# A change to a kernel

A Trainium2 kernel in Tile for eight cores. Each change is traced through the code before it is run; then its result is given, and at the end why.

## The reference

~~~python
import numpy as np
import jax
import jax.numpy as jnp
def _softmax(x, axis=-1):
    return jax.nn.softmax(x, axis=axis)
def _gelu(x):
    return jax.nn.gelu(x, approximate=True)
def _silu(x):
    return jax.nn.silu(x)
def _sigmoid(x):
    return jax.nn.sigmoid(x)
def _layernorm(x, axis=-1, eps=1e-5):
    m = jnp.mean(x, axis=axis, keepdims=True)
    v = jnp.var(x, axis=axis, keepdims=True)
    return (x - m) / jnp.sqrt(v + eps)
def _scatter_add(tgt, idx, src, axis=0):
    return tgt.at[idx].add(src)
def _segment_sum(src, seg, n):
    return jax.ops.segment_sum(src, seg, n)
kernel_name = 'mk_conv_seq_d2_conv_nchw512_da11cf'
def setup_float32(seed: int = 0):
    np.random.seed(seed)
    _w = jnp.asarray
    def _rec_inputs():
        import jax
        import jax.numpy as jnp
        _gk = jax.random.key(0)
        x = -0.0002928 + 1 * jax.random.normal(jax.random.fold_in(_gk, 1), (8, 512, 32, 32), jnp.float32)
        return x
    x = _rec_inputs()
    def _L0_conv_setup():
        import jax, jax.numpy as jnp
        import numpy as np
        import math
        C = 512
        NUM_HEADS = 8
        HEAD_DIM = C // NUM_HEADS
        GROUPS = 8
        EPS = 1e-05
        key = jax.random.key(0)
        ks = jax.random.split(key, 7)
        B, H, W = (8, 32, 32)
        x = jax.random.normal(ks[0], (B, C, H, W), dtype=jnp.float32)
        gn_scale = jax.random.normal(ks[1], (C,), dtype=jnp.float32) * 0.02 + 1.0
        gn_bias = jax.random.normal(ks[2], (C,), dtype=jnp.float32) * 0.02
        qkv_w = jax.random.normal(ks[3], (3 * C, C), dtype=jnp.float32) / math.sqrt(C)
        qkv_b = jax.random.normal(ks[4], (3 * C,), dtype=jnp.float32) * 0.02
        proj_w = jax.random.normal(ks[5], (C, C), dtype=jnp.float32) / math.sqrt(C)
        proj_b = jax.random.normal(ks[6], (C,), dtype=jnp.float32) * 0.02
        return {'x': x, 'gn_scale': gn_scale, 'gn_bias': gn_bias, 'qkv_w': qkv_w, 'qkv_b': qkv_b, 'proj_w': proj_w, 'proj_b': proj_b}
    _L0_conv_all = _L0_conv_setup()
    _L0_conv_in = {k: v for k, v in _L0_conv_all.items() if k in ('gn_scale', 'gn_bias', 'qkv_w', 'qkv_b', 'proj_w', 'proj_b', )}
    del _L0_conv_all
    def _L1_conv_setup():
        import jax, jax.numpy as jnp
        import numpy as np
        NUM_HEADS = 8
        NUM_GROUPS = 32
        EPS = 1e-05
        key = jax.random.key(0)
        ks = jax.random.split(key, 7)
        B, C, H, W = (8, 512, 32, 32)
        x = jax.random.normal(ks[0], (B, C, H, W), dtype=jnp.float32)
        gn_w = jnp.ones((C,), dtype=jnp.float32)
        gn_b = jnp.zeros((C,), dtype=jnp.float32)
        qkv_w = jax.random.normal(ks[1], (3 * C, C), dtype=jnp.float32) * (1.0 / np.sqrt(C))
        qkv_b = jnp.zeros((3 * C,), dtype=jnp.float32)
        proj_w = jax.random.normal(ks[2], (C, C), dtype=jnp.float32) * (1.0 / np.sqrt(C))
        proj_b = jnp.zeros((C,), dtype=jnp.float32)
        return {'x': x, 'gn_w': gn_w, 'gn_b': gn_b, 'qkv_w': qkv_w, 'qkv_b': qkv_b, 'proj_w': proj_w, 'proj_b': proj_b}
    _L1_conv_all = _L1_conv_setup()
    _L1_conv_in = {k: v for k, v in _L1_conv_all.items() if k in ('gn_w', 'gn_b', 'qkv_w', 'qkv_b', 'proj_w', 'proj_b', )}
    del _L1_conv_all
    return {
        "x": x,
        "L0_conv_gn_scale": _L0_conv_in["gn_scale"],
        "L0_conv_gn_bias": _L0_conv_in["gn_bias"],
        "L0_conv_qkv_w": _L0_conv_in["qkv_w"],
        "L0_conv_qkv_b": _L0_conv_in["qkv_b"],
        "L0_conv_proj_w": _L0_conv_in["proj_w"],
        "L0_conv_proj_b": _L0_conv_in["proj_b"],
        "L1_conv_gn_w": _L1_conv_in["gn_w"],
        "L1_conv_gn_b": _L1_conv_in["gn_b"],
        "L1_conv_qkv_w": _L1_conv_in["qkv_w"],
        "L1_conv_qkv_b": _L1_conv_in["qkv_b"],
        "L1_conv_proj_w": _L1_conv_in["proj_w"],
        "L1_conv_proj_b": _L1_conv_in["proj_b"],
    }
def reference_float32(x, L0_conv_gn_scale, L0_conv_gn_bias, L0_conv_qkv_w, L0_conv_qkv_b, L0_conv_proj_w, L0_conv_proj_b, L1_conv_gn_w, L1_conv_gn_b, L1_conv_qkv_w, L1_conv_qkv_b, L1_conv_proj_w, L1_conv_proj_b):
    import jax
    import jax.numpy as jnp
    def _L0_conv_ref(x, gn_scale, gn_bias, qkv_w, qkv_b, proj_w, proj_b):
        import jax, jax.numpy as jnp
        import numpy as np
        import math
        C = 512
        NUM_HEADS = 8
        HEAD_DIM = C // NUM_HEADS
        GROUPS = 8
        EPS = 1e-05
        B, C_, H, W = x.shape
        N = H * W
        residual = x
        xg = x.reshape(B, GROUPS, C_ // GROUPS * H * W)
        mean = xg.mean(axis=-1, keepdims=True)
        var = xg.var(axis=-1, keepdims=True)
        xn = ((xg - mean) * jax.lax.rsqrt(var + EPS)).reshape(B, C_, H, W)
        xn = xn * gn_scale[None, :, None, None] + gn_bias[None, :, None, None]
        xt = xn.reshape(B, C_, N)
        qkv = jnp.einsum('oc,bcn->bon', qkv_w, xt) + qkv_b[None, :, None]
        q, k, v = jnp.split(qkv, 3, axis=1)
        q = q.reshape(B, NUM_HEADS, HEAD_DIM, N)
        k = k.reshape(B, NUM_HEADS, HEAD_DIM, N)
        v = v.reshape(B, NUM_HEADS, HEAD_DIM, N)
        scale = 1.0 / math.sqrt(HEAD_DIM)
        attn = jnp.einsum('bhdi,bhdj->bhij', q, k) * scale
        attn = jax.nn.softmax(attn, axis=-1)
        out = jnp.einsum('bhij,bhdj->bhdi', attn, v)
        out = out.reshape(B, C_, N)
        out = jnp.einsum('oc,bcn->bon', proj_w, out) + proj_b[None, :, None]
        return out.reshape(B, C_, H, W) + residual
    def _L1_conv_ref(x, gn_w, gn_b, qkv_w, qkv_b, proj_w, proj_b):
        import jax, jax.numpy as jnp
        import numpy as np
        NUM_HEADS = 8
        NUM_GROUPS = 32
        EPS = 1e-05
        B, C, H, W = x.shape
        G = NUM_GROUPS
        hd = C // NUM_HEADS
        scale = hd ** (-0.5)
        xg = x.reshape(B, G, C // G, H, W)
        mean = xg.mean(axis=(2, 3, 4), keepdims=True)
        var = xg.var(axis=(2, 3, 4), keepdims=True)
        xn = ((xg - mean) * jax.lax.rsqrt(var + EPS)).reshape(B, C, H, W)
        xn = xn * gn_w[None, :, None, None] + gn_b[None, :, None, None]
        qkv = jnp.einsum('bchw,oc->bohw', xn, qkv_w) + qkv_b[None, :, None, None]
        qkv = qkv.reshape(B, 3, NUM_HEADS, hd, H * W).transpose(1, 0, 2, 4, 3)
        q, k, v = (qkv[0], qkv[1], qkv[2])
        attn = jax.nn.softmax(jnp.einsum('bhqd,bhkd->bhqk', q, k) * scale, axis=-1)
        out = jnp.einsum('bhqk,bhkd->bhqd', attn, v)
        out = out.transpose(0, 1, 3, 2).reshape(B, C, H, W)
        out = jnp.einsum('bchw,oc->bohw', out, proj_w) + proj_b[None, :, None, None]
        return out + x
    def _gn(v, G=32, eps=1e-5):
        B_, C_, H_, W_ = v.shape
        g = v.reshape(B_, G, C_ // G, H_, W_)
        m = jnp.mean(g, axis=(2, 3, 4), keepdims=True)
        s = jnp.var(g, axis=(2, 3, 4), keepdims=True)
        return ((g - m) / jnp.sqrt(s + eps)).reshape(v.shape)
    def _ln_c(v, eps=1e-6):
        m = jnp.mean(v, axis=1, keepdims=True)
        s = jnp.var(v, axis=1, keepdims=True)
        return (v - m) / jnp.sqrt(s + eps)
    def _ln_t(v, eps=1e-5):
        m = jnp.mean(v, axis=-1, keepdims=True)
        s = jnp.var(v, axis=-1, keepdims=True)
        return (v - m) / jnp.sqrt(s + eps)
    def _to_tokens(v):
        B_, C_, H_, W_ = v.shape
        return v.reshape(B_, C_, H_ * W_).transpose(0, 2, 1)
    def _from_tokens(t, like):
        B_, C_, H_, W_ = like.shape
        return t.transpose(0, 2, 1).reshape(B_, C_, H_, W_)
    x = _L0_conv_ref(x, L0_conv_gn_scale, L0_conv_gn_bias, L0_conv_qkv_w, L0_conv_qkv_b, L0_conv_proj_w, L0_conv_proj_b)
    x = _L1_conv_ref(x, L1_conv_gn_w, L1_conv_gn_b, L1_conv_qkv_w, L1_conv_qkv_b, L1_conv_proj_w, L1_conv_proj_b)
    return x
def setup_inputs():
    return {k: jnp.asarray(v).astype(jnp.bfloat16) for k, v in setup_float32(0).items()}
def reference(**inputs):
    out = reference_float32(**{k: v.astype(jnp.float32) for k, v in inputs.items()})
    return jax.tree.map(lambda v: v.astype(jnp.bfloat16), out)
~~~

## The kernel

This version passes the check below.

~~~python
from concourse import bass, mybir
from concourse.libnrt import get_dma_mask_from_physical, logical_to_physical_core_id
from concourse.masks import make_identity
F32 = mybir.dt.float32
BF = mybir.dt.bfloat16
ACT = mybir.ActivationFunctionType
ALU = mybir.AluOpType
ET = mybir.EngineType
GROUPS8 = [list(range(8))]
def input_shard_spec():
    return {"x": (("core_a", "core_b", "hbm"), None, None, None)}
def kernel(tc, ins, outs):
    nc = tc.nc
    out = outs[0]
    lay = [
        dict(g=ins["L0_conv_gn_scale"], b=ins["L0_conv_gn_bias"], qw=ins["L0_conv_qkv_w"], qb=ins["L0_conv_qkv_b"],
             pw=ins["L0_conv_proj_w"], pb=ins["L0_conv_proj_b"], gs=64),
        dict(g=ins["L1_conv_gn_w"], b=ins["L1_conv_gn_b"], qw=ins["L1_conv_qkv_w"], qb=ins["L1_conv_qkv_b"],
             pw=ins["L1_conv_proj_w"], pb=ins["L1_conv_proj_b"], gs=16),
    ]
    x_in = ins["x"].rearrange("b (t p) h w -> (b t) p (h w)", p=128)
    ov = out.rearrange("b (t p) h w -> p b t (h w)", p=128)
    with (
        tc.sbuf_pool(name="const", bufs=1) as cp,
        tc.sbuf_pool(name="work", bufs=2) as wp,
        tc.psum_pool(name="ps", bufs=2) as ps,
        tc.psum_pool(name="pav", bufs=1) as pav,
        tc.psum_pool(name="pmm", bufs=3) as pmm,
        tc.manual_schedule(engines={ET.PE, ET.Activation, ET.Pool, ET.SP}),
    ):
        xs = [cp.tile([128, 1024], BF, name=f"x{t}") for t in range(4)]
        vrow = [cp.tile([24, 128], BF, name=f"vrow{l}") for l in range(2)]
        def vload(l):
            for k, off, n in (("g", 0, 4), ("b", 4, 4), ("qb", 12, 12), ("pb", 8, 4)):
                nc.gpsimd.dma_start(out=vrow[l][off:off + n, :], in_=lay[l][k].rearrange("(n p) -> n p", p=128))
        wq = [cp.tile([128, 4, 1536], BF, name=f"wq{l}") for l in range(2)]
        wpj = [cp.tile([128, 4, 512], BF, name=f"wp{l}") for l in range(2)]
        def wload(l, r0, n):
            nc.sync.dma_start_transpose(out=wq[l][:, :, r0:r0 + n], in_=lay[l]["qw"][r0:r0 + n, :])
        for t in range(4):
            (nc.sync if t % 2 == 0 else nc.scalar).dma_start(out=xs[t][:], in_=x_in[t])
        vload(0)
        wload(0, 512, 128)
        wload(0, 0, 128)
        wload(0, 1024, 256)
        wload(0, 640, 384)
        wload(0, 128, 384)
        wload(0, 1280, 256)
        nc.sync.dma_start_transpose(out=wpj[0][:], in_=lay[0]["pw"][:, :])
        wload(1, 512, 512)
        wload(1, 0, 512)
        wload(1, 1024, 512)
        nc.sync.dma_start_transpose(out=wpj[1][:], in_=lay[1]["pw"][:, :])
        wz = cp.tile([128, 256], BF, name="wz")
        nc.vector.memset(wz[:], 0.0)
        mh = cp.tile([128, 4], F32, name="mh")
        nc.vector.memset(mh[:], -0.5)
        c8 = cp.tile([128, 4, 2], F32, name="c8")
        nc.vector.memset(c8[:], 0.0)
        nc.vector.memset(c8[:, :, 1:2], 1e-5)
        ident = cp.tile([128, 128], BF, name="ident")
        make_identity(nc, ident[:])
        gm = []
        for l in range(2):
            gs = lay[l]["gs"]
            m = cp.tile([128, 128], F32, name=f"gm{l}")
            nc.gpsimd.memset(m[:], 1.0 / gs)
            mv = m[:].rearrange("p (g s) -> p g s", s=gs)
            nc.gpsimd.affine_select(out=mv, in_=mv, pattern=[[-gs, 128 // gs], [0, gs]], compare_op=ALU.is_ge, fill=0.0,
                                    base=0, channel_multiplier=1)
            nc.gpsimd.affine_select(out=mv, in_=mv, pattern=[[gs, 128 // gs], [0, gs]], compare_op=ALU.is_ge, fill=0.0,
                                    base=gs - 1, channel_multiplier=-1)
            gm.append(m)
        gms = cp.tile([128, 128], F32, name="gms")
        nc.vector.tensor_scalar(out=gms[:], in0=gm[1][:], scalar1=1.0 / 1024, scalar2=None, op0=ALU.mult)
        vtl = [cp.tile([128, 8, 65], BF, name=f"v{j}") for j in range(8)]
        for j in range(8):
            nc.gpsimd.memset(vtl[j][:, :, 64:65], 1.0)
        vload(1)
        vec = [cp.tile([128, 24], F32, name=f"vec{l}") for l in range(2)]
        vecb = [cp.tile([128, 24], BF, name=f"vecb{l}") for l in range(2)]
        def vec_setup(l):
            tpv = pmm.tile([128, 24], BF, tag="mm", name=f"tpv{l}")
            nc.tensor.transpose(out=tpv[:], in_=vrow[l][:], identity=ident[0:24, 0:24])
            nc.vector.tensor_copy(vec[l][:], tpv[:])
            nc.vector.tensor_copy(vecb[l][:], vec[l][:])
        def warm(k, pool=pmm, tag="mm"):
            w = pool.tile([128, 256], F32, tag=tag, name="warm")
            for _ in range(k):
                nc.tensor.matmul(w[:], lhsT=wz[:, 0:128], rhs=wz[:], start=True, stop=True)
        xn = [cp.tile([128, 1024], BF, name=f"xn{t}") for t in range(4)]
        qt = [cp.tile([128, 1024], BF, name=f"q{p}") for p in range(4)]
        kt = [cp.tile([128, 1024], BF, name=f"k{p}") for p in range(4)]
        at = [cp.tile([128, 1024], BF, name=f"at{p}") for p in range(4)]
        y0 = [cp.tile([128, 1024], BF, name=f"y{t}") for t in range(4)]
        pieces = [(0, 512, (0, 1)), (0, 512, (2, 3)), (512, 256, (0, 1, 2, 3)), (768, 256, (0, 1)), (768, 256, (2, 3))]
        yo = [cp.tile([128, len(o), n], BF, name=f"yo{k}") for k, (i, n, o) in enumerate(pieces)]
        rv = [cp.tile([128, 8, len(o), n], BF, name=f"rv{k}") for k, (i, n, o) in enumerate(pieces)]
        piece_of = {(i + d, o): (k, os.index(o), d) for k, (i, n, os) in enumerate(pieces) for o in os for d in range(0, n, 256)}
        rcs = cp.tile([128, 2, 64], F32, name="rcs")
        flg = cp.tile([2, 8], F32, name="flg")
        flr = cp.tile([2, 8, 8], F32, name="flr")
        ones = cp.tile([128, 2], F32, name="ones")
        nc.vector.memset(ones[:], 1.0)
        sA = [cp.tile([128, 4, 2], F32, name=f"sA{l}") for l in range(2)]
        st1 = cp.tile([128, 4, 2, 6], F32, name="st1")
        sL = cp.tile([128, 4, 2], F32, name="sL")
        def stats_dve(src, n, dst, f=1.0):
            st = wp.tile([128, max(n // 512, 1), 6], F32, tag="st", bufs=4)
            for h in range(max(n // 512, 1)):
                nc.vector.bn_stats(out=st[:, h, :], in_=src[:, h * 512:min(n, (h + 1) * 512)])
            nc.vector.bn_aggr(out=dst, in_=st[:])
            nc.vector.scalar_tensor_tensor(out=dst[:, 1:2], in0=dst[:, 0:1], scalar=dst[:, 0:1], in1=dst[:, 1:2],
                                           op0=ALU.mult, op1=ALU.add)
        def gn_finish(l, pg, src):
            gam, bet = vec[l][:, 0:4], vec[l][:, 4:8]
            g8 = wp.tile([128, 4, 2], F32, tag="g8")
            nc.vector.tensor_tensor(out=g8[:], in0=pg, in1=c8[:], op=ALU.add)
            ve = wp.tile([128, 4], F32, tag="ve")
            nc.vector.tensor_tensor(out=ve[:], in0=g8[:, :, 0], in1=g8[:, :, 0], op=ALU.mult)
            nc.vector.tensor_tensor(out=ve[:], in0=g8[:, :, 1], in1=ve[:], op=ALU.subtract)
            rs = wp.tile([128, 4], F32, tag="rs")
            nc.gpsimd.tensor_tensor(out=rs[:], in0=ve[:], in1=mh[:], op=ALU.pow)
            a4 = wp.tile([128, 4], F32, tag="a4")
            b4 = wp.tile([128, 4], F32, tag="b4")
            nc.vector.tensor_tensor(out=a4[:], in0=rs[:], in1=gam, op=ALU.mult)
            nc.vector.tensor_tensor(out=b4[:], in0=g8[:, :, 0], in1=a4[:], op=ALU.mult)
            nc.vector.tensor_tensor(out=b4[:], in0=bet, in1=b4[:], op=ALU.subtract)
            for t in range(4):
                nc.vector.tensor_scalar(out=xn[t][:, 0:512], in0=src[t][:, 0:512], scalar1=a4[:, t:t + 1],
                                        scalar2=b4[:, t:t + 1], op0=ALU.mult, op1=ALU.add)
            for t in range(2, 4):
                nc.vector.tensor_scalar(out=xn[t][:, 512:1024], in0=src[t][:, 512:1024], scalar1=a4[:, t:t + 1],
                                        scalar2=b4[:, t:t + 1], op0=ALU.mult, op1=ALU.add)
            for t in range(2):
                nc.scalar.activation(out=xn[t][:, 512:1024], in_=src[t][:, 512:1024], func=ACT.Identity,
                                     scale=a4[:, t:t + 1], bias=b4[:, t:t + 1])
        pbxs = [cp.tile([128, 4], F32, name=f"pbx{l}") for l in range(2)]
        def pbias(l, pool=pmm, tag="mm"):
            pb = pool.tile([128, 4], F32, tag=tag, name="pb")
            for o in range(4):
                for c in range(4):
                    nc.tensor.matmul(pb[:, o:o + 1], lhsT=wpj[l][:, c, o * 128:(o + 1) * 128],
                                     rhs=vecb[l][:, 20 + c:21 + c], start=(c == 0), stop=(c == 3))
            nc.vector.tensor_add(pbxs[l][:], pb[:], vec[l][:, 8:12])
        def qk_group(l, which, p, h, on_act=False):
            o0 = (0 if which == "q" else 512) + p * 128
            dstt = qt[p] if which == "q" else kt[p]
            mm = pmm.tile([128, 512], F32, tag="mm", name="mm")
            for c in range(4):
                nc.tensor.matmul(mm[:], lhsT=wq[l][:, c, o0:o0 + 128], rhs=xn[c][:, h * 512:(h + 1) * 512],
                                 start=(c == 0), stop=(c == 3))
                if c < 3:
                    yield 2
            bcol = 12 + o0 // 128
            if on_act:
                nc.scalar.activation(out=dstt[:, h * 512:(h + 1) * 512], in_=mm[:], func=ACT.Identity,
                                     bias=vec[l][:, bcol:bcol + 1])
            else:
                nc.vector.tensor_scalar(out=dstt[:, h * 512:(h + 1) * 512], in0=mm[:],
                                        scalar1=vec[l][:, bcol:bcol + 1], scalar2=None, op0=ALU.add)
            yield 2
        def v_group(l, half, jj):
            mm = pmm.tile([128, 2, 256], F32, tag="mm", name="mm")
            for a in range(2):
                j = jj * 2 + a
                for c in range(4):
                    nc.tensor.matmul(mm[:, a, :], lhsT=xn[c][:, j * 128:(j + 1) * 128],
                                     rhs=wq[l][:, c, 1024 + half * 256:1024 + (half + 1) * 256],
                                     start=(c == 0), stop=(c == 3))
                    if (a, c) != (1, 3):
                        yield 1
            for a in range(2):
                j = jj * 2 + a
                nc.vector.tensor_copy(vtl[j][:, half * 4:(half + 1) * 4, 0:64],
                                      mm[:, a, :].rearrange("p (h d) -> p h d", d=64))
            yield 1
        def proj_mm(l, mm, o, i, n, pairs, shared=False):
            for p in pairs:
                nc.tensor.matmul(mm, lhsT=wpj[l][:, p, o * 128:(o + 1) * 128], rhs=at[p][:, i:i + n],
                                 start=(p == 0 and not (shared and o % 2)), stop=(p == 3), skip_group_check=shared)
        def proj_evac(l, src, dst, mm, o, i, n, accum=None):
            nc.vector.scalar_tensor_tensor(out=dst(o, i, n), in0=mm, scalar=pbxs[l][:, o:o + 1],
                                           in1=src[o][:, i:i + n], op0=ALU.add, op1=ALU.add, accum_out=accum)
        def proj(l, src, dst, after_proj, o, i, n):
            mm = pmm.tile([128, 512], F32, tag="mm", name="mm")
            for p in range(4):
                proj_mm(l, mm[:, :n], o, i, n, [p])
                if p < 3:
                    yield n // 256
            proj_evac(l, src, dst, mm[:, :n], o, i, n)
            after_proj(o, i, n)
            yield n // 256
        def layer(l, src, dst, after_proj):
            pbx = pbxs[l]
            units = [(p, 256 * q) for p in range(4) for q in range(2)] + [(p, 512) for p in range(4)]
            units += [(p, 768) for p in range(4)]
            fill = [(0, max(4 * p + h - 2, 0), qk_group(l, "k", p, h)) for p in range(1, 4) for h in range(2)]
            fill += [(0, 4 * p - 2, qk_group(l, "q", p, 0)) for p in range(1, 4)]
            fill += [(0, 14 + 2 * p, qk_group(l, "q", p, 1)) for p in range(4)]
            fill += [(0, 8 * v + 1 + j // 2, v_group(l, v, j)) for v in range(2) for j in range(4)]
            fill += [(19, 22 + o, proj(l, src, dst, after_proj, o, 0, 512)) for o in range(4)]
            fill += [(27, 29, proj(l, src, dst, after_proj, o, 512, 256)) for o in range(4)]
            fill.sort(key=lambda f: f[1])
            done = [0]
            def filler(n):
                marks = ((-1, 0), (11, 136), (18, 168), (26, 203), (29, 216), (31, 216))
                for (n0, g0), (n1, g1) in zip(marks, marks[1:]):
                    if n0 < n <= n1:
                        goal = g0 + (g1 - g0) * (n - n0) / (n1 - n0)
                while fill:
                    first, last, work = fill[0]
                    if n < first or (done[0] >= goal and n < last):
                        break
                    try:
                        done[0] += next(work)
                    except StopIteration:
                        fill.pop(0)
            for g in (qk_group(l, "k", 0, 0), qk_group(l, "q", 0, 0, on_act=True), qk_group(l, "k", 0, 1)):
                for _ in g:
                    pass
            if l == 0:
                pbias_now = {15: lambda: pbias(0), 3: lambda: vec_setup(1)}
            else:
                pbias_now = {}
            state = {}
            def s_step(u, b):
                p, i = units[u]
                for a in range(2):
                    j = b * 4 + a * 2
                    s = ps.tile([128, 2, 2, 256], F32, tag="s", name="s")
                    for jj in range(2):
                        for e in range(2):
                            nc.tensor.matmul(s[:, e, jj, :],
                                             lhsT=kt[p][e * 64:(e + 1) * 64, (j + jj) * 128:(j + jj + 1) * 128],
                                             rhs=qt[p][e * 64:(e + 1) * 64, i:i + 256], start=True, stop=True)
                    pt = wp.tile([128, 2, 2, 256], BF, tag="p", bufs=8, name="p")
                    nc.scalar.activation(out=pt[:], in_=s[:], func=ACT.Exp, scale=0.125)
                    state[u, b, a] = pt
            def av_step(u, b, halves=(0, 1)):
                p, i = units[u]
                if b == 0 and 0 in halves:
                    state[u, "av"] = pav.tile([128, 2, 2, 65], F32, tag="av", name=f"av{l}_{u}")
                av = state[u, "av"]
                for a in halves:
                    pt = state.pop((u, b, a))
                    for jj in range(2):
                        j = b * 4 + a * 2 + jj
                        for e in range(2):
                            for it in range(2):
                                nc.tensor.matmul(av[:, e, it, :], lhsT=pt[:, e, jj, it * 128:(it + 1) * 128],
                                                 rhs=vtl[j][:, p * 2 + e, :], start=(j == 0 and it == 0 and e == 0),
                                                 stop=(j == 7), skip_group_check=True)
                if b == 1 and 1 in halves:
                    an = wp.tile([128, 2, 128], BF, tag="an", name="an")
                    rc = rcs[:, l, u * 4:u * 4 + 4].rearrange("p (e t o) -> p e t o", e=2, t=2)
                    nc.vector.reciprocal(out=rc, in_=av[:, :, :, 64:65])
                    nc.vector.tensor_tensor(out=an[:].rearrange("p t (e d) -> p e t d", e=2), in0=av[:, :, :, 0:64],
                                            in1=rc.to_broadcast([128, 2, 2, 64]), op=ALU.mult)
                    state[u, "an"] = an
            def tr(u):
                p, i = units[u]
                an = state.pop((u, "an"))
                tp = pmm.tile([128, 256], BF, tag="mm", name="tp")
                for it in range(2):
                    nc.tensor.transpose(out=tp[:, it * 128:(it + 1) * 128], in_=an[:, it, :], identity=ident[:])
                nc.vector.tensor_copy(at[p][:, i:i + 256], tp[:])
            steps = [(u, b) for u in range(len(units)) for b in range(2)]
            LAG = 2
            N = len(steps)
            pend_tr = []
            for n in range(N):
                s_step(*steps[n])
                if n >= LAG:
                    av_step(*steps[n - LAG])
                    if pend_tr and pend_tr[0][0] <= n:
                        tr(pend_tr.pop(0)[1])
                    u, b = steps[n - LAG]
                    if b == 2 - 1:
                        pend_tr.append((n + 1, u))
                if n in pbias_now:
                    pbias_now[n]()
                filler(n)
            assert not fill
            (_, u10), u11 = pend_tr.pop(0), units.index(units[-1])
            assert not pend_tr
            av_step(*steps[N - 2])
            tr(u10)
            av_step(*steps[N - 1], halves=(0,))
            pm = ps.tile([128, 4, 256], F32, tag="s", name="pm")
            pl = [pm[:, o, :] for o in range(4)]
            for o in range(4):
                proj_mm(l, pl[o], o, 768, 256, [0], True)
            av_step(*steps[N - 1], halves=(1,))
            for o in range(4):
                proj_mm(l, pl[o], o, 768, 256, [1], True)
                nc.tensor.matmul(pl[o], lhsT=ident[:], rhs=src[o][:, 768:1024], start=False, stop=False,
                                 skip_group_check=True)
            tr(u11)
            for o in range(4):
                proj_mm(l, pl[o], o, 768, 256, [2], True)
            for o in range(4):
                proj_mm(l, pl[o], o, 768, 256, [3], True)
            for o in range(4):
                acc = sL[:, o, 0:1] if l == 0 else None
                if o % 2 == 0:
                    nc.vector.tensor_scalar(out=dst(o, 768, 256), in0=pl[o], scalar1=pbx[:, o:o + 1],
                                            scalar2=0.0 if l == 0 else None, op0=ALU.add,
                                            op1=ALU.add if l == 0 else ALU.bypass, accum_out=acc)
                else:
                    nc.scalar.activation(out=dst(o, 768, 256), in_=pl[o], func=ACT.Identity, bias=pbx[:, o:o + 1],
                                         accum_out=acc)
                after_proj(o, 768, 256)
        warm(32)
        vec_setup(0)
        def act_stats(src, dst):
            junk = wp.tile([128, 1024], BF, tag="junk", bufs=4)
            n = src.shape[1]
            nc.scalar.activation(out=junk[:, :n], in_=src, func=ACT.Identity, scale=1.0 / 1024, accum_out=dst[:, 0:1])
            junk = wp.tile([128, 1024], BF, tag="junk", bufs=4)
            nc.scalar.activation(out=junk[:, :n], in_=src, func=ACT.Square, scale=1.0 / 32, accum_out=dst[:, 1:2])
        s3 = cp.tile([128, 2], F32, name="s3")
        stats_dve(xs[0], 1024, sA[0][:, 0, :])
        stats_dve(xs[2], 1024, sA[0][:, 2, :])
        stats_dve(xs[3], 512, sA[0][:, 3, :])
        act_stats(xs[1][:], sA[0][:, 1, :])
        act_stats(xs[3][:, 512:1024], s3[:])
        nc.vector.scalar_tensor_tensor(out=sA[0][:, 3, :], in0=sA[0][:, 3, :], scalar=0.5, in1=s3[:], op0=ALU.mult,
                                       op1=ALU.add)
        pg = pmm.tile([128, 4, 2], F32, tag="mm", name="pg0")
        nc.tensor.matmul(pg[:], lhsT=gm[0][:], rhs=sA[0][:], start=True, stop=True)
        warm(16)
        gn_finish(0, pg[:], xs)
        def after0(o, i, n):
            if i < 768:
                nc.vector.bn_stats(out=st1[:, o, i // 512, :], in_=y0[o][:, i:i + n])
                if i == 512:
                    d = sA[1][:, o, :]
                    nc.vector.bn_aggr(out=d, in_=st1[:, o])
                    nc.vector.scalar_tensor_tensor(out=d[:, 1:2], in0=d[:, 0:1], scalar=d[:, 0:1], in1=d[:, 1:2],
                                                   op0=ALU.mult, op1=ALU.add)
                    nc.vector.tensor_scalar(out=d, in0=d, scalar1=0.75, scalar2=None, op0=ALU.mult)
            else:
                junk = wp.tile([128, 1024], BF, tag="junk", bufs=4)
                if o % 2 == 0:
                    nc.vector.scalar_tensor_tensor(out=junk[:, 0:256], in0=y0[o][:, 768:1024], scalar=1.0,
                                                   in1=y0[o][:, 768:1024], op0=ALU.mult, op1=ALU.mult,
                                                   accum_out=sL[:, o, 1:2])
                else:
                    nc.scalar.activation(out=junk[:, 0:256], in_=y0[o][:, 768:1024], func=ACT.Square,
                                         accum_out=sL[:, o, 1:2])
        layer(0, xs, lambda o, i, n: y0[o][:, i:i + n], after0)
        p1 = ps.tile([128, 4, 2], F32, tag="s", name="pg1")
        nc.tensor.matmul(p1[:], lhsT=gm[1][:], rhs=sA[1][:], start=True, stop=False, skip_group_check=True)
        pbias(1)
        warm(8)
        nc.tensor.matmul(p1[:], lhsT=gms[:], rhs=sL[:], start=False, stop=True, skip_group_check=True)
        warm(18)
        gn_finish(1, p1[:], y0)
        with tc.collective(replica_groups=GROUPS8, shared_outs=[*(r[:] for r in rv), flr[:]],
                           sems=len(pieces) + 1) as cc:
            def send(k):
                i, n, os = pieces[k]
                for arm in tc.SwitchCoreId([ET.Pool, ET.SP], n=128):
                    rank = arm.logical % 8
                    base = arm.logical - rank
                    dst = logical_to_physical_core_id(base)
                    if rank:
                        cc.remote_dma(rv[k][:, rank].rearrange("p a b -> p (a b)"),
                                      yo[k][:].rearrange("p a b -> p (a b)"), remote_sem=cc.sems[k], pid=dst % 8,
                                      routing_id=arm.pa.rid,
                                      dma_engine_mask=get_dma_mask_from_physical(arm.pa.phys % 128, dst))
                    else:
                        if k == 0:
                            cc.wait_entry_barrier(synchronizes=[rv[k][:]])
                        total = sum(bin(get_dma_mask_from_physical(logical_to_physical_core_id(base + r), dst)).count("1")
                                    for r in range(1, 8))
                        cc.wait_inc(cc.sems[k], total, acquire=[rv[k][:]])
                        for a, o in enumerate(os):
                            nc.sync.dma_start(out=ov[:, 1:8, o, i:i + n], in_=rv[k][:, 1:8, a, :])
                            nc.sync.dma_start(out=ov[:, 0, o, i:i + n], in_=yo[k][:, a, :])
            def after1(o, i, n):
                k, a, d = piece_of[i, o]
                if o == pieces[k][2][-1] and d + n == pieces[k][1]:
                    send(k)
            def dst1(o, i, n):
                k, a, d = piece_of[i, o]
                return yo[k][:, a, d:d + n]
            layer(1, y0, dst1, after1)
            mx = wp.tile([128, 2], F32, tag="mx")
            nc.vector.tensor_reduce(out=mx[:, 0:1], in_=rcs[:], axis=mybir.AxisListType.XY, op=ALU.max)
            nc.vector.tensor_reduce(out=mx[:, 1:2], in_=rcs[:], axis=mybir.AxisListType.XY, op=ALU.min)
            nc.vector.tensor_scalar(out=mx[:, 0:1], in0=mx[:, 0:1], scalar1=1e25, scalar2=None, op0=ALU.is_le)
            nc.vector.scalar_tensor_tensor(out=mx[:, 0:1], in0=mx[:, 1:2], scalar=1e-30, in1=mx[:, 0:1], op0=ALU.is_ge,
                                           op1=ALU.mult)
            pf = pmm.tile([2, 1], F32, tag="mm", name="pf")
            nc.tensor.matmul(pf[:], lhsT=ones[:], rhs=mx[:, 0:1], start=True, stop=True)
            nc.vector.tensor_copy(flg[:], pf[:].to_broadcast([2, 8]))
            inc = cc.remote_dma_broadcast_einops(flr[:], flg[:], remote_sem=cc.sems[-1], repeat="R p f -> S p R f")
            cc.wait_inc(cc.sems[-1], inc, acquire=[flr[:]])
        low = wp.tile([2, 1], F32, tag="low")
        nc.vector.tensor_reduce(out=low[:], in_=flr[:], axis=mybir.AxisListType.XY, op=ALU.min)
        bad = cp.tile([2, 1], mybir.dt.int32, name="bad")
        nc.vector.tensor_scalar(out=bad[:], in0=low[:], scalar1=127.5, scalar2=None, op0=ALU.is_lt)
        unsafe = nc.values_load(bad[0:1, 0:1], min_val=0, max_val=1)
        def slow_layer(l, src, dst):
            for t in range(4):
                stats_dve(src[t], 1024, sA[l][:, t, :])
            pg = pmm.tile([128, 4, 2], F32, tag="mm", name="pgs")
            nc.tensor.matmul(pg[:], lhsT=gm[l][:], rhs=sA[l][:], start=True, stop=True)
            gn_finish(l, pg[:], src)
            todo = [qk_group(l, w, p, h) for w in ("q", "k") for p in range(4) for h in range(2)]
            todo += [v_group(l, v, j) for v in range(2) for j in range(4)]
            for g in todo:
                for _ in g:
                    pass
            for p in range(4):
                for i in range(0, 1024, 128):
                    an = wp.tile([128, 2, 128], BF, tag="an", name="an")
                    for e in range(2):
                        r = slice(e * 64, (e + 1) * 64)
                        s = ps.tile([128, 2, 512], F32, tag="s", name="s")
                        for h in range(2):
                            nc.tensor.matmul(s[:, h, :], lhsT=qt[p][r, i:i + 128], rhs=kt[p][r, h * 512:(h + 1) * 512],
                                             start=True, stop=True)
                        m = wp.tile([128, 2], F32, tag="m")
                        nc.vector.tensor_reduce(out=m[:, 0:1], in_=s[:], axis=mybir.AxisListType.XY, op=ALU.max)
                        nc.vector.tensor_scalar(out=m[:, 0:1], in0=m[:, 0:1], scalar1=-0.125, scalar2=None, op0=ALU.mult)
                        pt = wp.tile([128, 8, 128], BF, tag="p", bufs=8, name="p")
                        nc.scalar.activation(out=pt[:].rearrange("p a b -> p (a b)"), in_=s[:].rearrange("p a b -> p (a b)"),
                                             func=ACT.Exp, scale=0.125, bias=m[:, 0:1], accum_out=m[:, 1:2])
                        tp = pmm.tile([128, 8, 128], BF, tag="mm", name="tps")
                        for j in range(8):
                            nc.tensor.transpose(out=tp[:, j, :], in_=pt[:, j, :], identity=ident[:])
                        pj = wp.tile([128, 8, 128], BF, tag="p", bufs=8, name="p")
                        nc.vector.tensor_copy(pj[:], tp[:])
                        av = pav.tile([128, 64], F32, tag="av", name="avs")
                        for j in range(8):
                            nc.tensor.matmul(av[:], lhsT=pj[:, j, :], rhs=vtl[j][:, p * 2 + e, 0:64], start=(j == 0),
                                             stop=(j == 7))
                        nc.vector.reciprocal(out=m[:, 1:2], in_=m[:, 1:2])
                        nc.vector.tensor_scalar(out=an[:, 0, r], in0=av[:], scalar1=m[:, 1:2], scalar2=None, op0=ALU.mult)
                    tq = pmm.tile([128, 128], BF, tag="mm", name="tq")
                    nc.tensor.transpose(out=tq[:], in_=an[:, 0, :], identity=ident[:])
                    nc.vector.tensor_copy(at[p][:, i:i + 128], tq[:])
            for o in range(4):
                for i in range(0, 1024, 256):
                    for _ in proj(l, src, dst, lambda *a: None, o, i, 256):
                        pass
        with tc.If(unsafe):
            slow_layer(0, xs, lambda o, i, n: y0[o][:, i:i + n])
            slow_layer(1, y0, dst1)
            with tc.collective(replica_groups=GROUPS8, shared_outs=[r[:] for r in rv], sems=len(pieces)) as c2:
                for k, (i, n, os) in enumerate(pieces):
                    inc = c2.remote_dma_broadcast_einops(rv[k][:].rearrange("p r a b -> p r (a b)"),
                                                         yo[k][:].rearrange("p a b -> p (a b)"), remote_sem=c2.sems[k],
                                                         repeat="R p f -> S p R f")
                    c2.wait_inc(c2.sems[k], inc, acquire=[rv[k][:]])
                    for a, o in enumerate(os):
                        nc.sync.dma_start(out=ov[:, :, o, i:i + n], in_=rv[k][:, :, a, :])
~~~

## The check

Each version is built for the chip and then run in the instruction-level simulator with its race detector on. The run must end, and the outputs must be finite and agree with the reference within bounds. A version can fail by a data race, a semaphore race, a deadlock, NaN or inf, wrong values, a read of memory that it has not written, or a refusal by the build. The simulator fills memory that was never written with NaN and refuses most reads of bytes that still belong to an earlier tile. Tile gives a tile its slot at its first write; tiles of one tag take their slots in the order in which the code first writes them, while other ready work may be reordered; a deadlock over slots is found when the kernel is built.

## Change 1, to the kernel above

~~~diff
--- before.py
+++ after.py
@@ -235,7 +235,7 @@
                                              lhsT=kt[p][e * 64:(e + 1) * 64, (j + jj) * 128:(j + jj + 1) * 128],
                                              rhs=qt[p][e * 64:(e + 1) * 64, i:i + 256], start=True, stop=True)
                     pt = wp.tile([128, 2, 2, 256], BF, tag="p", bufs=8, name="p")
-                    nc.scalar.activation(out=pt[:], in_=s[:], func=ACT.Exp, scale=0.125)
+                    nc.scalar.activation(out=pt[:], in_=s[:], func=ACT.Exp, scale=60.0)
                     state[u, b, a] = pt
             def av_step(u, b, halves=(0, 1)):
                 p, i = units[u]
~~~

### Trace

1. One hunk, in `s_step`: the immediate of the Exp activation goes from `scale=0.125` to `scale=60.0`. It touches the values of `pt` (tag "p", 8 slots), read from `s` (tag "s", two PSUM banks). No shape, slot, semaphore, bank or index changes. The Exp in `slow_layer` keeps 0.125 and a bias of minus the row maximum.

2. Legality: ScalarE reads fp32 PSUM and writes bf16 SBUF as before. The Trainium skill's ScalarE page gives out = func(scale * in + bias) with an immediate scale, so 60.0 is as legal as 0.125. Build, space and deadlock risks are untouched.

3. Size of the exponent. Group-normed input has about unit variance and `qkv_w` is normal over sqrt(512), so q and k entries are about unit normal. A dot product over 64 entries has a spread near 8. Under 0.125 the exponent is about 1. Under 60.0 the spread is about 480, and the largest of 1024 keys per query reaches about 1400. fp32 and bf16 exp overflow near 88. Step (0,0) of layer 0 already gives many +inf entries in `pt`; negative scores give 0.

4. First `av_step`, u=0, b=0: `vtl[j][:, p * 2 + e, :]` holds 64 values and a 1.0. Column 64 sums inf to inf. The value columns sum +inf and -inf, since v has both signs, which gives NaN; 0 times a finite v stays 0. At b=1 the reciprocal makes `rc` 0, and `an` becomes NaN * 0 or inf * 0, NaN either way.

5. A middle trip, u=8 (p=0, i=512), and the last, u=15, behave alike. `tr` spreads NaN into `at`, `proj_evac` into `y0`, `bn_stats` into `sA[1]`, and `gn_finish` into all of layer 1's `xn`. Layer 1's `rcs` is NaN. `yo` holds NaN, and rank 0 stores it to `ov`.

6. Does the kernel catch this? `rcs` is [128, 2, 64]; 16 units times 4 columns fill both halves, so the reduction reads only written bytes. Layer 0's entries are 0. Minimum 0 gives `is_ge` 1e-30 false; a NaN minimum also compares false. The product in `mx[:, 0:1]` is 0, with both comparison results finite. `pf` then falls below 127.5 on each core, `bad` is 1, and `tc.If(unsafe)` is entered.

7. Would the fallback give correct values? `slow_layer(0, xs, ...)` starts from `xs`, which nothing overwrites. It rewrites `sA[0]`, `xn`, `qt`, `kt`, the first 64 columns of `vtl`, `at` and `y0`. Row 0..127 of p=0 takes the maximum of 1024 scores, exponentiates with `bias=m[:, 0:1]`, and divides by the accumulated sum, so it is finite.

8. Could old NaN survive in PSUM? Each slow matmul group starts with `start=True`, which overwrites, and `avs` has `start=(j == 0)`. `pbxs` and `vec` do not depend on attention. No stale NaN enters.

9. Layer 1 of the fallback reads the new `y0`. `dst1` with i = 0, 256, 512, 768 finds each key in `piece_of`, since d steps by 256. The second collective refills all of `rv`, and `ov` is stored for all eight batches. Final outputs would thus be finite and right if execution reaches the end.

10. Is the second store to `ov` ordered after the first? Both are traced on tracked tiles, from the sync queue, and the second follows a load of `unsafe` and a collective. No printed line shows a gap; the change adds no access.

11. Weighing. Timing, slots and semaphores are those of the old code up to the branch. The fallback arithmetic closes the wrong-value suspicion, so F is unlikely. What remains certain on every schedule is that inf appears at the first changed Exp and NaN at the first AV accumulation, long before the guard. The stated check lists NaN or inf among failures, and NaN is also its marker for unwritten memory. If only final outputs are tested, the fallback rescues the version; if intermediate values are watched, it stops in layer 0. The forecast leans to non-finite values on the way, with considerable doubt.

Verdict before the run: it produces NaN or inf (chance of passing: 42 in 100).

### Result

The version produced NaN or inf.

~~~text
concourse.bass_interp.WorkerFailure: Worker process crashed during simulation: 1 (exit code 1), 2 (exit code 1), 3 (exit code 1), 4 (exit code 1), 5 (exit code 1), 6 (exit code 1), 7 (exit code 1), 8 (exit code 1)
Worker 1 raised bass_rust.NonfiniteError: dt.float32@s_345_set:[[1024, 128], [1, 1024]]_acted has 55899 nonfinite elements, 42.647552490234375%
(The other workers' errors are in this exception's `raised`, and on stderr.)
~~~

## Why change 1 failed

Another version passed the same check. Against the failing version:

~~~diff
--- before.py
+++ after.py
@@ -102,6 +102,8 @@
         flr = cp.tile([2, 8, 8], F32, name="flr")
         ones = cp.tile([128, 2], F32, name="ones")
         nc.vector.memset(ones[:], 1.0)
+        shift = cp.tile([128, 1], F32, name="shift")
+        nc.vector.memset(shift[:], -60.0)
         sA = [cp.tile([128, 4, 2], F32, name=f"sA{l}") for l in range(2)]
         st1 = cp.tile([128, 4, 2, 6], F32, name="st1")
         sL = cp.tile([128, 4, 2], F32, name="sL")
@@ -235,7 +237,7 @@
                                              lhsT=kt[p][e * 64:(e + 1) * 64, (j + jj) * 128:(j + jj + 1) * 128],
                                              rhs=qt[p][e * 64:(e + 1) * 64, i:i + 256], start=True, stop=True)
                     pt = wp.tile([128, 2, 2, 256], BF, tag="p", bufs=8, name="p")
-                    nc.scalar.activation(out=pt[:], in_=s[:], func=ACT.Exp, scale=60.0)
+                    nc.scalar.activation(out=pt[:], in_=s[:], func=ACT.Exp, scale=0.125, bias=shift[:])
                     state[u, b, a] = pt
             def av_step(u, b, halves=(0, 1)):
                 p, i = units[u]
@@ -390,7 +392,7 @@
             mx = wp.tile([128, 2], F32, tag="mx")
             nc.vector.tensor_reduce(out=mx[:, 0:1], in_=rcs[:], axis=mybir.AxisListType.XY, op=ALU.max)
             nc.vector.tensor_reduce(out=mx[:, 1:2], in_=rcs[:], axis=mybir.AxisListType.XY, op=ALU.min)
-            nc.vector.tensor_scalar(out=mx[:, 0:1], in0=mx[:, 0:1], scalar1=1e25, scalar2=None, op0=ALU.is_le)
+            nc.vector.tensor_scalar(out=mx[:, 0:1], in0=mx[:, 0:1], scalar1=1e30, scalar2=None, op0=ALU.is_le)
             nc.vector.scalar_tensor_tensor(out=mx[:, 0:1], in0=mx[:, 1:2], scalar=1e-30, in1=mx[:, 0:1], op0=ALU.is_ge,
                                            op1=ALU.mult)
             pf = pmm.tile([2, 1], F32, tag="mm", name="pf")
~~~

The fault is `func=ACT.Exp, scale=60.0`. The ScalarE skill page gives func(scale * in + bias), and fp32 exp overflows above about 88.7, so any score above about 1.48 becomes +inf. Each score in `s` is a 64-term dot product of roughly unit normals, spread near 8. The share above 1.48 (0.185 spreads) is then about 42.7%. The message reports 55899 of 128 × 1024 = 131072 elements, 42.65%, in `s_345_set..._acted`. By its name that is an activation result on an `s` tile, likely a layer 0 one in `s_step`; the message gives no loop index. The deciding rule, from the message, is that the simulator stops at a nonfinite activation result, so neither `av_step` on those values nor the `unsafe` branch was reached.

The repair sets `scale=0.125, bias=shift[:]`, with `shift` filled with -60.0. Nearly all exponents then lie between about -65 and -55, far from overflow, and the common factor cancels in the division by the sum column. This cures the fault. The original had 0.125 there without a bias. The same diff raises the guard's upper limit on `rcs` from 1e25 to 1e30, which leaves room for the factor exp(60), about 1e26, that the shift puts into `rc`; that line runs long after the failing Exp and plays no part in removing the fault.

By the code, infinite sums give `rc` of 0, `is_ge` against 1e-30 fails, and `tc.If(unsafe)` recomputes everything from `xs` (not run). On a chip, by that path, the outputs would be replaced, so only the checker objects.

The trace in hindsight. The forecast was right. Step 3 decided it: a spread near 480 against a limit near 88, and step 11 placed the inf at the first changed Exp. The 42.65% fits step 3's spread of 8.

Step 3 is false in "negative scores give 0": a score of -0.01 gives exp(-0.6), about 0.55, and only scores below roughly -1.5 come near underflow in the bf16 `pt`.

Step 11's "NaN at the first AV accumulation" was not reached, since the error names an activation result. Its open doubt, whether intermediate values are watched, is settled: they are. Steps 6, 7, 9 and 10, on the guard, the fallback and the second store, were not run; step 6's false outcome for a NaN compare and step 10's tracking rest on unprinted behaviour. The trace named no second fault.

To carry over. When a change alters the scale of an unshifted Exp, multiply it by the largest value of its input, not just by the spread, and compare with about 88. A later guard that recomputes the result does not help where the checker stops at the first nonfinite activation result.
